# A change to a kernel

A Trainium2 kernel in raw Bass. Each change is traced through the code before it is run; then its result is given, and at the end why.

## The inputs

From the reference program:

~~~python
kernel_name = 'mk_conv_attn_hybrid_d4_conv_nhwc256_r2_a1ea43'
~~~

The reference program's inputs, by name, type and shape:

~~~text
x: float32 [8, 32, 32, 128]
L0_conv_om_kernel: float32 [3, 3, 128, 27]
L0_conv_om_bias: float32 [27]
L0_conv_kernel: float32 [1152, 128]
L0_conv_bias: float32 [1, 1, 1, 128]
L2_attn_Wq: float32 [128, 128]
L2_attn_bq: float32 [128]
L2_attn_Wk: float32 [128, 128]
L2_attn_bk: float32 [128]
L2_attn_Wv: float32 [128, 128]
L2_attn_bv: float32 [128]
L2_attn_Wo: float32 [128, 128]
L2_attn_bo: float32 [128]
L2_ffn_router_w: float32 [8, 128]
L2_ffn_w1: float32 [8, 128, 128]
L2_ffn_b1: float32 [8, 128]
L2_ffn_w2: float32 [8, 128, 128]
L2_ffn_b2: float32 [8, 128]
L3_attn_W_in: float32 [584, 128]
L3_attn_conv_w: float32 [320, 4]
L3_attn_conv_b: float32 [320]
L3_attn_dt_bias: float32 [8]
L3_attn_A_log: float32 [8]
L3_attn_Dp: float32 [8]
L3_attn_gnorm_w: float32 [256]
L3_attn_norm_w: float32 [128]
L3_attn_W_out: float32 [128, 256]
L3_ffn_router_w: float32 [8, 128]
L3_ffn_w1: float32 [8, 341, 128]
L3_ffn_w2: float32 [8, 128, 341]
L3_ffn_w3: float32 [8, 341, 128]
~~~

## The kernel

This version passes the check below. Parts that the changes do not touch are left out, as marked.

~~~python
import math
from contextlib import ExitStack
import numpy as np
import concourse.bass as bass
from concourse import mybir
IMAGES, HEIGHT, WIDTH, C = 8, 32, 32, 128
P = 128
TOK = HEIGHT * WIDTH
NT = TOK // P
ROWS = P // WIDTH
TAPS = 9
OM = 3 * TAPS
GROUP = 4
PADH = HEIGHT + 2
CELL = WIDTH + 2
QUAD = 4 * C
TG = 3
NG = NT * TAPS // TG
PARTS = TAPS // TG
BACK = 32
KEYS = BACK + P
WINDOWS = (4, 16, 32)
NW = len(WINDOWS)
E8 = 8
HEADS, HDIM, STATE = 8, 32, 32
INNER = HEADS * HDIM
XBC = INNER + 2 * STATE
CONVK = 4
ZDT = INNER + HEADS
HID = 341
HTILES = (128, 128, HID - 256)
HALF = 512
UT = NT // 2
RANKS = [int(r) for r in np.round(np.linspace(1.0, TOK - 1, C))]
GN_EPS, LN_EPS, RMS1_EPS, RMS2_EPS = 1e-5, 1e-5, float(np.finfo(np.float32).eps), 1e-5
NEG = -1e30
# ... lines 37 to 39 left out
ORDER = dict(
# ... lines 41 to 128 left out
def rank_groups(k):
    assert all(r // 8 == c for c, r in enumerate(RANKS))
    groups = []
    for c, r in enumerate(RANKS):
        if groups and groups[-1][2] == r % 8 // k:
            groups[-1][1] += 1
        else:
            groups.append([c, 1, r % 8 // k])
    return groups
def build(nc, A, IMGS=IMAGES):
    F32, BF16, I32, U32 = mybir.dt.float32, mybir.dt.bfloat16, mybir.dt.int32, mybir.dt.uint32
    ALU, ACT, AX = mybir.AluOpType, mybir.ActivationFunctionType, mybir.AxisListType
    ctx = ExitStack()
    with ctx:
        def sb(name, shape, dt=F32):
            return ctx.enter_context(nc.sbuf_tensor(name, shape, dt))
# ... lines 145 to 147 left out
        later = sb("later", [P, P])
# ... lines 149 to 151 left out
        band = sb("band", [P, NW, KEYS])
        base = sb("base", [P, 2, NT * TAPS])
        rev = sb("rev", [P, E8])
        eps_ln = sb("eps_ln", [P, 1])
        eps_rms = sb("eps_rms", [P, 1])
        om_w = sb("om_w", [P, TAPS, OM])
        om_b = sb("om_b", [OM, 1])
        conv_w = sb("conv_w", [P, TAPS, C])
        conv_bias = sb("conv_bias", [P, C])
# ... lines 161 to 178 left out
        x_tok = sb("x_tok", [P, NT, C])
        xn_pad = sb("xn_pad", [P, PADH, CELL])
        xn_tok = sb("xn_tok", [P, NT, C])
        x1_tok = xn_tok
# ... lines 183 to 188 left out
        w4 = sb("w4", [P, NT * TAPS, 4])
        gath = sb("gath", [P, 2, TG, QUAD])
        diag = sb("diag", [P, 2, TG * 4, P])
        om_t = diag[0:OM].rearrange("p a n q -> p (a n q)")[:, 0:TOK]
        cols = sb("cols", [P, TAPS, P])
        colf = cols[:].rearrange("p k c -> p (k c)")
        n2 = 2 * NT * TAPS
        def pair(at):
            return colf[:, at * n2:(at + 1) * n2].rearrange("p (d n) -> p d n", d=2)
        pos, posi, cell, gt, wym = pair(0), pair(1).bitcast(I32), pair(2), pair(3), pair(4)
        frac = colf[:, 5 * n2:7 * n2].rearrange("p (s d n) -> p s d n", s=2, d=2)
        yn_t = sb("yn_t", [P, TOK])
        sd = sb("sd", [P, 2, HALF])
        absd = sb("absd", [P, HALF])
        minus = sb("minus", [P, P])
        corr = sb("corr", [P, UT, TOK])
        srt_a = sb("srt_a", [P, UT, TOK])
        srt_b = sb("srt_b", [P, UT, TOK])
        tc = sb("tc", [P, UT, C])
        td = sb("td", [P, UT, C])
# ... lines 209 to 232 left out
        ARENA = 8192
        arena = sb("arena", [P, ARENA])
        used = [0]
        def carve(n, *dims):
            a = arena[:, used[0]:used[0] + n]
            used[0] += n
            assert used[0] <= ARENA, used
            if len(dims) == 2:
                return a.rearrange("p (a b) -> p a b", b=dims[1])
            if len(dims) == 3:
                return a.rearrange("p (a b c) -> p a b c", b=dims[1], c=dims[2])
            return a
# ... lines 245 to 286 left out
        act2 = sb("act2", [P, ACT2_SLOTS, HALF])
        bank = [ctx.enter_context(nc.psum_tensor(f"bank{i}", [P, HALF], F32)) for i in range(8)]
        FB, CB, MB = bank[0:2], bank[2:5], bank[5:8]
        quads = nc.dram_tensor("quads", [CELL * CELL, QUAD], F32, kind="Internal").ap()
        IMG = dict(
            x_in=16, x_t=4, xt_sb=4, gn_mom=4, gn_avg=4, gn_std=2, gn_scale=2, gn_out=6, xn_back=2, xn_tok=2,
            om_done=2, om_t=2, om_ps=1, om_sb=1, sig=1, quad_out=16 * 16, idx=1, w4=1,
            gath0=16 * TG * NG // 2, gath1=16 * TG * NG // 2, diag=NG, colt=NG, cols=NG, conv=NT, x1=NT,
            corr_mm=24, corr_sb=16, sd=1, absd=8, x2_copy=1, out0=16, out1=16, dve_F=17, dve_C0=47, dve_C1=48)
        UNIT = dict(
            corr_used=1, ranked=1,
            ln_v=3, ln_std=3, ln_r=3, ln_u=2, ln_ut=2, ln_utsb=2, qkv=4, qkv_sb=4, score=2, arec=2, masked=2,
            expd=2, probd=2, prob_ps=2, prob_sb=2, ctx_ps=1, ctx_sb=1, att_out=1, t1=1,
            e1_in0=96, e1_in1=96, e1_in2=64, logit=1, g_e=1, g_exp=1, gated=1, gt_ps=1, gt_sb=1, h_ps=E8, gelu=E8, gy=E8, y1_acc=E8,
            y1_ps=E8, t2=1,
            xn3=1, res=1, xn3_ps=1, xn3_t=1, zx_ps=2 * UT, zx_sb=2 * UT, bc_ps=2, bc_sb=2, dt_abs=1, dt_exp=1, dt_w=1,
            dt_ln=1, la=1, ysd=1, xdt=1, cum=1, ecum=1, xdr=1, cbt=1, cbt_sb=1, ds_ps=2, state=2, steps=UT, seg=UT,
            decay=UT, mix=UT, y_ps=UT, yn=UT, rms_sq=UT, rms_std=1, yt_ps=2, yt_sb=2, o_ps=1, t3=1,
            m_ln_v=1, m_std=1, m_r=1, m_u=1, m_ut=1, m_utsb=1, m_logit=1, m_ge=1, m_gexp=1, m_gated=1,
            e2_in0=80 * 4, e2_in1=80 * 4, gate_diag=E8, m_ps=7 * E8, m_sb=4 * E8, hh=3 * E8, y2_ps=3 * E8, out_sb=1,
            dve_S=54, dve_M=18)
        sem = {n: ctx.enter_context(nc.semaphore(n)) for n in (*IMG, *UNIT)}
        loaded = ctx.enter_context(nc.semaphore("loaded"))
        early = ctx.enter_context(nc.semaphore("early"))
        prep = ctx.enter_context(nc.semaphore("prep"))
        n_loads = [0]
        passed = ctx.enter_context(nc.semaphore("passed"))
        def img(name, i, k=None):
            return i * IMG[name] + (IMG[name] if k is None else k)
        def unit(name, i, h, k=None):
            return i * (2 * UNIT[name]) + (h * UNIT[name] + (UNIT[name] if k is None else k))
        def settle(eng):
            eng.sem_inc(passed, 1)
        class Chain:
            def __init__(self, eng, name, first, size):
                self.eng, self.name, self.first, self.size, self.n = eng, name, first, size, 0
            def put(self, ins):
                ins.then_inc(sem[self.name], 1)
                self.n += 1
            def wait(self):
                self.eng.wait_ge(sem[self.name], self.first + self.n)
            def __call__(self, ins):
                self.put(ins)
                self.wait()
            def end(self):
                assert self.n == self.size, (self.name, self.n)
        V, T, SC = nc.vector, nc.tensor, nc.scalar
        SCALE = 1.0 / math.sqrt(C)
        def sp_load(sp):
            for dst, name in ((ident, "c_ident"), (gavg, "c_gavg")):
                sp.dma_start(dst[:], A[name]).then_inc(early, 16)
            def load(dst, src):
                sp.dma_start(dst, src).then_inc(loaded, 16)
                n_loads[0] += 1
            for dst, name in ((tri, "c_tri"), (later, "c_later")):
                load(dst[:], A[name])
            load(tc[:, 0], A["c_future"])
            load(band[:], A["c_band"])
            load(base[:], A["c_base"])
            load(rev[:], A["c_rev"])
            load(om_w[:], A["L0_conv_om_kernel"].rearrange("a b c o -> c (a b) o"))
            load(om_b[:], A["L0_conv_om_bias"].rearrange("(o a) -> o a", a=1))
            load(conv_w[:], A["L0_conv_kernel"].rearrange("(t c) f -> c t f", c=C))
            load(conv_bias[:], A["L0_conv_bias"].rearrange("a b c f -> (a b c f)").partition_broadcast(P))
            for n, w in enumerate("qkvo"):
                load(wqkvo[:, n], A["L2_attn_W" + w])
            for n, w in enumerate("qkv"):
                load(bqk[:, n:n + 1], A["L2_attn_b" + w].rearrange("(c a) -> c a", a=1))
            load(bo_row[:], A["L2_attn_bo"].partition_broadcast(P))
            load(router1[:], A["router1_t"])
            load(router2[:], A["router2_t"])
            load(b1[:], A["b1_t"])
            load(b2[:], A["L2_ffn_b2"])
            load(w_zdt[:], A["w_zdt_t"])
            for k in range(CONVK):
                load(w_xbc[:, k], A["w_xbc_t"])
            load(cb_row[:], A["L3_attn_conv_b"].partition_broadcast(P))
            load(dt_bias[:], A["L3_attn_dt_bias"].partition_broadcast(P))
            load(neg_a[:], A["L3_attn_A_log"].partition_broadcast(P))
            load(dskip[:], A["L3_attn_Dp"].partition_broadcast(P))
            load(gnorm[:], A["gnorm_t"])
            load(rms_w[:], A["L3_attn_norm_w"].rearrange("(c a) -> c a", a=1))
            load(w_out[:], A["w_out_t"])
            load(gath[:].rearrange("p a b q -> p (a b q)")[:, 0:CONVK * XBC],
                 A["conv_w_t"].rearrange("a b -> (a b)").partition_broadcast(P))
        def sp_zero_quads(sp):
            sp.wait_ge(prep, 1)
            flat = quads.rearrange("a b -> (a b)").rearrange("(p n) -> p n", p=P)
            n = flat.shape[1]
            step = UT * TOK
            za = srt_a[:].rearrange("p a b -> p (a b)")
            for o in range(0, n, step):
                w = min(step, n - o)
                sp.dma_start(flat[:, o:o + w], za[:, 0:w]).then_inc(loaded, 16)
                n_loads[0] += 1
        def dve_prep(dve):
            V.memset(srt_a[:], 0.0)
            V.memset(ones[:], 1.0)
            V.memset(xn_pad[:], 0.0)
            V.memset(eps_ln[:], LN_EPS)
            V.memset(eps_rms[:], RMS1_EPS * LN_EPS).then_inc(prep, 1)
        def dve_prep_late(dve):
            dve.wait_ge(early, 16 * 2)
            dve.wait_ge(loaded, 16 * n_loads[0])
            cw = gath[:].rearrange("p a b q -> p (a b q)")[:, 0:CONVK * XBC]
            V.tensor_tensor(w_xbc[:].rearrange("p k c -> p (k c)"), w_xbc[:].rearrange("p k c -> p (k c)"), cw,
                            ALU.mult)
            V.tensor_scalar(bqk[:, 0:1], bqk[:, 0:1], -SCALE, None, ALU.mult)
            V.tensor_copy(ident_h[:], ident[:])
            V.tensor_scalar(minus[:], ident[:], -1.0, None, ALU.mult)
            V.tensor_scalar(tc[:, 1], ones[:], bqk[:, 2:3], None, ALU.mult)
            V.tensor_copy(future_h[:], tc[:, 0]).then_inc(prep, 1)
            yield
            dve.wait_ge(prep, 4)
            V.tensor_tensor(bo_row[:], bo_row[:], CB[0][:, 0:C], ALU.add)
            V.tensor_scalar(neg_a[:], neg_a[:], -1.0, None, ALU.mult).then_inc(prep, 1)
            dve.wait_ge(prep, 5)
            yield
        def act_prep(act):
            act.wait_ge(early, 16 * 2)
            act.wait_ge(loaded, 16 * n_loads[0])
            act.wait_ge(prep, 2)
            SC.activation(neg_a[:], neg_a[:], ACT.Exp).then_inc(prep, 1)
            yield
            act.wait_ge(prep, 5)
            yield
        def pe_prep(pe):
            pe.wait_ge(loaded, 16 * n_loads[0])
            pe.wait_ge(prep, 3)
            T.matmul(CB[0][:, 0:C], tc[:, 1], wqkvo[:, 3], start=True, stop=True).then_inc(prep, 1)
            yield
            pe.wait_ge(prep, 5)
            yield
        def others_prep(eng):
            eng.wait_ge(early, 16 * 2)
            eng.wait_ge(loaded, 16 * n_loads[0])
            eng.wait_ge(prep, 5)
        def rows16(h, dy=1, dx=1):
            return xn_pad[:, 16 * h + dy:16 * h + dy + 16, dx:dx + WIDTH]
        def half4(buf, h):
            return buf[:, 4 * h:4 * h + 4].rearrange("p t c -> p (t c)")
        def flat(buf):
            return buf.rearrange("p t c -> p (t c)")
        def sp_x(sp, i):
            sp.wait_ge(sem["conv"], img("conv", i, 0))
            settle(sp)
            sp.dma_start(x_tok[:], A["x"][bass.ds(i, 1)].rearrange("a (t r) w c -> (a r w) t c", t=NT)).then_inc(sem["x_in"], 16)
        def sp_F(sp, i):
            q = quads.rearrange("(y x) (s c) -> y x s c", x=CELL, c=C)
            sp.wait_ge(sem["xn_tok"], img("xn_tok", i, 2))
            settle(sp)
# ... lines 438 to 441 left out
            for dy in range(2):
                for dx in range(2):
                    for r in range(ROWS):
                        there = q[r + 1 - dy:r + 2 - dy + HEIGHT - ROWS:ROWS, 1 - dx:1 - dx + WIDTH, 2 * dy + dx]
                        sp.dma_start(there.rearrange("t x c -> x t c"),
                                     xn_tok[WIDTH * r:WIDTH * (r + 1)]).then_inc(sem["quad_out"], 16)
                yield
        def pe_gn(pe, i, n, src):
            for h in range(2):
                for t in range(4):
                    ins = T.transpose(FB[h][:, t * P:(t + 1) * P], src[:, 4 * h + t], ident[:])
                ins.then_inc(sem["x_t"], 1)
                yield
            for k in range(2):
                pe.wait_ge(sem["gn_mom"], img("gn_mom", i, 2 * n + k + 1))
                T.matmul(FB[0][:, k:k + 1], gavg[:], mv[:, (0, 4)[k]:(0, 4)[k] + 1], start=True, stop=True).then_inc(sem["gn_avg"], 1)
                yield
# ... lines 459 to 474 left out
        def dve_gn(dve, i, n, link):
# ... lines 476 to 478 left out
            dve.wait_ge(sem["xt_sb"], img("xt_sb", i, 2 * n + 2))
            link(V.bn_stats(bst[:, 1], yn_t[:, HALF:TOK]))
            settle(dve)
            V.bn_aggr(mv[:, 0:2], bst[:]).then_inc(sem["gn_mom"], 1)
            yield
            dve.wait_ge(sem["gn_avg"], img("gn_avg", i, 2 * n + 1))
            link(V.tensor_copy(mv[:, 2:3], FB[0][:, 0:1]))
            link(V.tensor_tensor(mv[:, 3:4], mv[:, 0:1], mv[:, 2:3], ALU.subtract))
            V.scalar_tensor_tensor(mv[:, 4:5], mv[:, 3:4], mv[:, 3:4], mv[:, 1:2], ALU.mult, ALU.add).then_inc(sem["gn_mom"], 1)
            yield
            dve.wait_ge(sem["gn_std"], img("gn_std", i, n + 1))
            link(V.reciprocal(mv[:, 6:7], mv[:, 5:6]))
            V.scalar_tensor_tensor(mv[:, 7:8], mv[:, 2:3], -1.0, mv[:, 6:7], ALU.mult, ALU.mult).then_inc(sem["gn_scale"], 1)
            yield
        def pe_pre(pe, i):
            pe.wait_ge(sem["x_in"], img("x_in", i))
            pe.wait_ge(sem["corr_sb"], img("corr_sb", i, 0))
            yield from pe_gn(pe, i, 0, x_tok)
            for h in range(2):
                pe.wait_ge(sem["gn_out"], img("gn_out", i, 2 * h + 2))
                for t in range(4 * h, 4 * h + 4):
                    ins = T.transpose(FB[h][:, t % 4 * P:(t % 4 + 1) * P], yn_t[:, t * P:(t + 1) * P], ident[:])
                ins.then_inc(sem["xn_back"], 1)
                yield
            if isinstance(i, int) and i == 0:
                yield from pe_prep(pe)
            for h in range(2):
                pe.wait_ge(sem["xn_tok"], img("xn_tok", i, h + 1))
                for k in range(TAPS):
                    ins = T.matmul(FB[h][0:OM, :], om_w[:, k], rows16(h, k // 3, k % 3), start=(k == 0), stop=(k == TAPS - 1))
                    if k == TAPS - 1:
                        ins.then_inc(sem["om_done"], 1)
                    if k % 3 == 2:
                        yield
            pe.wait_ge(sem["om_t"], img("om_t", i))
            settle(pe)
            for t in range(NT):
                ins = T.transpose(FB[0][:, t * OM:(t + 1) * OM], om_t[:, t * P:(t + 1) * P], ident[0:OM, 0:OM])
            ins.then_inc(sem["om_ps"], 1)
            yield
            for g in range(NG):
                t, part = divmod(g, PARTS)
                pe.wait_ge(sem["gath%d" % (g % 2)], img("gath%d" % (g % 2), i, 16 * TG * (g // 2 + 1)))
                pe.wait_ge(sem["diag"], img("diag", i, g + 1))
                q = 4 * t + part
                if q == 0:
                    pe.wait_ge(sem["om_sb"], img("om_sb", i))
                    pe.wait_ge(sem["sig"], img("sig", i))
                elif part == 1:
                    pe.wait_ge(sem["x1"], img("x1", i, t))
                elif part == 0:
                    pe.wait_ge(sem["cols"], img("cols", i, g))
                else:
                    pe.wait_ge(sem["cols"], img("cols", i, g - 1))
                for k in range(TG):
                    for s in range(4):
                        ins = T.matmul(FB[q % 2][:, k * P:(k + 1) * P], gath[:, g % 2, k, s * C:(s + 1) * C],
                                       diag[:, g % 2, 4 * k + s], start=(s == 0), stop=(s == 3))
                ins.then_inc(sem["colt"], 1)
# ... lines 538 to 568 left out
        def act_diag(act, i, g):
            if g >= 2:
                act.wait_ge(sem["colt"], img("colt", i, g - 1))
            w = w4[:, TG * g:TG * (g + 1)].rearrange("p k s -> p (k s)")
            for n in range(4 * TG):
                ins = SC.activation(diag[:, g % 2, n], ident[:], ACT.Copy, scale=w[:, n:n + 1])
                if n % 4 == 3 and n < 4 * TG - 1:
                    yield
            ins.then_inc(sem["diag"], 1)
            yield
        def act_pre(act, i):
            yield from act_gn(act, i, 0)
            for h in range(2):
# ... lines 582 to 585 left out
                yield
            if isinstance(i, int) and i == 0:
                yield from act_prep(act)
            for h in range(2):
                act.wait_ge(sem["om_done"], img("om_done", i, h + 1))
                SC.activation(om_t[:, h * HALF:(h + 1) * HALF], FB[h][0:OM, :], ACT.Identity, bias=om_b[:, 0:1]).then_inc(sem["om_t"], 1)
                yield
            act.wait_ge(sem["om_ps"], img("om_ps", i))
# ... lines 594 to 600 left out
            for g in range(NG):
                t, part = divmod(g, PARTS)
                act.wait_ge(sem["colt"], img("colt", i, g + 1))
                if part == 0 and t:
                    act.wait_ge(sem["conv"], img("conv", i, t))
                SC.activation(cols[:, TG * part:TG * (part + 1)].rearrange("p k c -> p (k c)"),
# ... lines 607 to 617 left out
        def act_corr(act, i, h):
            for t in range(4 * h, 4 * h + 4):
# ... lines 620 to 623 left out
                for k in range(2):
                    act.wait_ge(sem["corr_mm"], img("corr_mm", i, 3 * t + 2 + k))
                    if k == 0 and t % 4 == 0:
                        act.wait_ge(sem["corr_used"], unit("corr_used", i, h, 0))
                    SC.activation(there[:, :, k], FB[1 - k][:].rearrange("p (b w) -> p b w", w=2), ACT.Identity,
                                  scale=0.5 / C).then_inc(sem["corr_sb"], 1)
                    yield
        def dve_pre(dve, i):
            link = Chain(dve, "dve_F", img("dve_F", i, 0), IMG["dve_F"])
            yield from dve_gn(dve, i, 0, link)
            if isinstance(i, int) and i == 0:
                yield from dve_prep_late(dve)
            dve.wait_ge(sem["om_sb"], img("om_sb", i))
            off = oms[:, :, 0:2 * TAPS].rearrange("p t (k d) -> p t k d", d=2)
            for d in range(2):
                ins = V.tensor_tensor(pos[:, d].rearrange("p (t k) -> p t k", k=TAPS),
                                      base[:, d].rearrange("p (t k) -> p t k", k=TAPS), off[:, :, :, d], ALU.add)
            link.put(ins)
            yield
            link.wait()
            link(V.tensor_scalar(pos[:], pos[:], 0.0, float(HEIGHT + 1), ALU.max, ALU.min))
            link(V.tensor_copy(posi[:], pos[:]))
            link.put(V.tensor_copy(cell[:], posi[:]))
# ... lines 647 to 652 left out
            link.wait()
            V.scalar_tensor_tensor(idx[:], cell[:, 0], float(CELL), cell[:, 1], ALU.mult, ALU.add).then_inc(sem["idx"], 1)
            yield
            link(V.tensor_tensor(frac[:, 1], pos[:], cell[:], ALU.subtract))
# ... lines 657 to 673 left out
            dve.wait_ge(sem["corr_sb"], img("corr_sb", i, 0))
            V.tensor_tensor(sd[:, 1], yn_t[:, 0:HALF], yn_t[:, HALF:TOK], ALU.subtract)
            V.tensor_tensor(sd[:, 0], yn_t[:, 0:HALF], yn_t[:, HALF:TOK], ALU.add).then_inc(sem["sd"], 1)
            yield
            link.end()
        def pool_F(pool, i):
# ... lines 680 to 683 left out
            for g in range(NG):
# ... lines 685 to 687 left out
                for k in range(TG):
                    pool.indirect_dma_start(gath[:, g % 2, k], None, quads,
                                            bass.IndirectOffsetOnAxis(idx[:, TG * g + k:TG * g + k + 1], 0)
                                            ).then_inc(sem["gath%d" % (g % 2)], 16)
                yield
        def pe_F(pe, i, tail, head):
            if tail:
                yield from pe_corr(pe, i, 1)
            if head:
                yield from pe_pre(pe, i + 1)
                yield from pe_corr(pe, i + 1, 0)
        def act_F(act, i, tail, head):
            if tail:
                act.wait_ge(sem["ranked"], unit("ranked", i, 0, 0))
                SC.activation(x2_tok[:], x1_tok[:], ACT.Identity).then_inc(sem["x2_copy"], 1)
                yield
                yield from act_corr(act, i, 1)
            if head:
                yield from act_pre(act, i + 1)
                yield from act_corr(act, i + 1, 0)
        def dve_S(dve, i, h):
# ... lines 709 to 712 left out
            def compare(size, src, dst):
                lo, hi = src[:, :, 0:size // 2], src[:, :, size // 2:size]
                V.tensor_tensor(dst[:, :, 0:size // 2], lo, hi, ALU.max)
                yield
                return V.tensor_tensor(dst[:, :, size // 2:size], lo, hi, ALU.min)
            def runs(buf, m):
                return buf[:].rearrange("p g (b m) -> p (g b) m", m=m)
# ... lines 720 to 724 left out
            m = 8
            while m <= TOK:
                if m > 8:
                    link.wait()
# ... lines 729 to 733 left out
                def pairs(buf, k):
                    y = buf[:, :, k:m - k].rearrange("p r (c s k) -> p r c s k", s=2, k=k)
                    return y[:, :, :, 0], y[:, :, :, 1]
                def edges(buf, at, k):
                    return buf.rearrange("p r (c k) -> p r c k", k=k)[:, :, at:m // k - at:m // k - 1 - 2 * at]
                def eighth(buf, e):
                    return buf[:, :, e * m // 8:(e + 1) * m // 8]
                k = m // 4
                while k >= 2:
                    lo, hi = pairs(here, k)
                    out_lo, out_hi = pairs(there, k)
                    link.wait()
                    V.tensor_tensor(out_lo, lo, hi, ALU.max)
                    yield
                    if m == 8:
                        link.put(V.tensor_tensor(hi, lo, hi, ALU.min))
                        yield
                        link.wait()
                        link.put(V.tensor_copy(lo, out_lo))
                        yield
                        break
                    if k == 2:
                        V.tensor_copy(edges(there, 0, 2), edges(here, 0, 2))
                    elif k < m // 4:
                        V.tensor_copy(edges(there, 1, k // 2), edges(here, 1, k // 2))
                    link.put(V.tensor_tensor(out_hi, lo, hi, ALU.min))
                    yield
                    if k == 2:
# ... lines 762 to 764 left out
                    if k == m // 4:
                        for e, a, b in ((1, here, there), (3, there, there), (5, there, here)):
                            lo, hi = eighth(a, e), eighth(b, e + 1)
                            ops = [(e, ALU.max), (e + 1, ALU.min)]
                            for out, side in (reversed(ops) if e == 1 else ops):
# ... lines 770 to 821 left out
        def cell8(buf, block, cnt, at, k):
            return buf[:].rearrange("p g (b e) -> p g b e", e=8)[:, :, block:block + cnt, at:at + k]
        def utile(t):
            return u_t[:, 3 + t * P:3 + (t + 1) * P]
        uall = u_t[:, 3:3 + HALF]
        def row4(row):
            return row.unsqueeze(1).to_broadcast([P, UT, C])
# ... lines 829 to 842 left out
        def act_norm(dst, src, scale, shift):
            for t in range(UT):
                ins = SC.activation(dst[:, t], src[:, t], ACT.Identity, bias=shift[:, t:t + 1], scale=scale[:, t:t + 1])
            return ins
        def transposes(out, src, rows=P):
            for t in range(UT):
                ins = T.transpose(out[0:rows, t * P:(t + 1) * P], src[:, t], ident[:])
            return ins
        def sp_C(sp, i, h):
            for e in range(E8):
                if e >= E1_SLOTS:
                    sp.wait_ge(sem["y1_ps"], unit("y1_ps", i, h, e - E1_SLOTS + 1))
                else:
                    sp.wait_ge(sem["y1_ps"], unit("y1_ps", i, h, 0))
                settle(sp)
                sp.dma_start(e1w[:, e % E1_SLOTS, 0], A["L2_ffn_w1"][e]).then_inc(sem["e1_in%d" % (e % E1_SLOTS)], 16)
                sp.dma_start(e1w[:, e % E1_SLOTS, 1], A["L2_ffn_w2"][e]).then_inc(sem["e1_in%d" % (e % E1_SLOTS)], 16)
                yield
        def pe_C(pe, i, h):
            yield from pe_att(pe, i, h)
            yield from pe_moe1(pe, i, h)
            yield from pe_ssm(pe, i, h)
        def act_C(act, i, h):
            yield from act_att(act, i, h)
            yield from act_moe1(act, i, h)
            yield from act_ssm(act, i, h)
        def dve_C(dve, i, h):
            link = Chain(dve, "dve_C%d" % h, img("dve_C%d" % h, i, 0), IMG["dve_C%d" % h])
            yield from dve_att(dve, i, h, link)
            yield from dve_moe1(dve, i, h, link)
            yield from dve_ssm(dve, i, h, link)
            link.end()
# ... lines 875 to 930 left out
        def act_ln(act, i, h, n, src):
            act.wait_ge(sem["ln_v"], unit("ln_v", i, h, n + 1))
            SC.activation(lnsd[:, 0, 0], lnmv[:, :, 1], ACT.Sqrt, bias=eps_ln[:, 0:1]).then_inc(sem["ln_std"], 1)
            yield
            act.wait_ge(sem["ln_r"], unit("ln_r", i, h, n + 1))
            act_norm(u, src, lnsd[:, 1, 0], nmr[:, 0]).then_inc(sem["ln_u"], 1)
            yield
        def dve_ln(dve, i, h, n, src, link):
            stats(dve, link, src, lnst, lnmv, "ln_v")
            yield
            dve.wait_ge(sem["ln_std"], unit("ln_std", i, h, n + 1))
            link(V.reciprocal(lnsd[:, 1, 0], lnsd[:, 0, 0]))
            V.scalar_tensor_tensor(nmr[:, 0], lnmv[:, :, 0], -1.0, lnsd[:, 1, 0], ALU.mult, ALU.mult).then_inc(sem["ln_r"], 1)
            yield
        def act_att(act, i, h):
# ... lines 946 to 960 left out
            act.wait_ge(sem["qkv"], unit("qkv", i, h, 3))
            SC.activation(flat(v_tok), CB[0][:], ACT.Identity).then_inc(sem["qkv_sb"], 1)
            yield
            act.wait_ge(sem["qkv"], unit("qkv", i, h, 4))
            if h == 0:
                SC.activation(v_halo[:], CB[0][0:BACK, HALF - P:HALF], ACT.Identity)
            SC.activation(flat(v_past)[0:BACK], CB[0][0:BACK, :], ACT.Identity).then_inc(sem["qkv_sb"], 1)
            yield
            for p in range(2):
# ... lines 970 to 991 left out
            act.wait_ge(sem["att_out"], unit("att_out", i, h))
            SC.activation(flat(tb), CB[0][:], ACT.Identity).then_inc(sem["t1"], 1)
            yield
        def dve_att(dve, i, h, link):
            dve.wait_ge(sem["ranked"], unit("ranked", i, h))
            yield from dve_ln(dve, i, h, 0, tc, link)
            for p in range(2):
                dve.wait_ge(sem["score"], unit("score", i, h, p + 1))
                s = CB[1 + p][:].rearrange("p (t k) -> p t k", t=2)[:, :, 0:KEYS]
                link(V.tensor_tensor(sm[:, 2 * p:2 * p + 2], s.unsqueeze(2).to_broadcast([P, 2, NW, KEYS]),
                                     band[:].unsqueeze(1).to_broadcast([P, 2, NW, KEYS]), ALU.add))
                V.tensor_reduce(nmax[:, 2 * p:2 * p + 2], sm[:, 2 * p:2 * p + 2], AX.X, ALU.min).then_inc(sem["masked"], 1)
                yield
            for p in range(2):
                dve.wait_ge(sem["expd"], unit("expd", i, h, p + 1))
                V.reciprocal(arec[:, 2 * p:2 * p + 2], asum[:, 2 * p:2 * p + 2]).then_inc(sem["arec"], 1)
                yield
        def dve_route(dve, i, h, logits, rows, gl, gp, gv, oh, gates, link, sums, name_e, name_x):
            def ex8(row):
                return rows[:, row].unsqueeze(2).to_broadcast([P, UT, E8])
# ... lines 1012 to 1086 left out
        def act_moe1(act, i, h):
# ... lines 1088 to 1097 left out
            def gate_y(e):
                act.wait_ge(sem["y1_ps"], unit("y1_ps", i, h, e + 1))
                if e >= 2:
                    act.wait_ge(sem["y1_acc"], unit("y1_acc", i, h, e - 1))
                for t in range(UT):
                    ins = SC.activation(gated_y[:, e % 2, t * P:(t + 1) * P], CB[2][:, t * P:(t + 1) * P], ACT.Copy,
                                        scale=gates[:, t, e:e + 1])
                ins.then_inc(sem["gy"], 1)
# ... lines 1106 to 1114 left out
            act.wait_ge(sem["y1_acc"], unit("y1_acc", i, h))
            SC.activation(flat(td[:]), CB[0][:], ACT.Identity).then_inc(sem["t2"], 1)
            yield
        def dve_moe1(dve, i, h, link):
            dve.wait_ge(sem["t1"], unit("t1", i, h))
            yield from dve_ln(dve, i, h, 1, tb, link)
            dve.wait_ge(sem["logit"], unit("logit", i, h))
            for last in dve_route(dve, i, h, CB[2][:, 0:UT * E8].rearrange("p (t e) -> p t e", e=E8), gsm, gl, gp, gv, oh1, gates, link,
                                  False, "g_e", "g_exp"):
                if last is not None:
                    last.then_inc(sem["gated"], 1)
                yield
        def heads(ap):
            return ap.rearrange("p (h d) -> p h d", d=HDIM)
        def hb(ap, n=HDIM):
            return ap.unsqueeze(2).to_broadcast([ap.shape[0], HEADS, n])
        def heads4(ap):
            return ap.rearrange("p t (h d) -> p t h d", d=HDIM)
        def hb4(ap):
            return ap.unsqueeze(3).to_broadcast([P, UT, HEADS, HDIM])
# ... lines 1135 to 1180 left out
            def seg(c):
                pe.wait_ge(sem["steps"], unit("steps", i, h, c + 1))
                if c:
                    pe.wait_ge(sem["decay"], unit("decay", i, h, c))
                else:
                    pe.wait_ge(sem["state"], unit("state", i, h))
                    pe.wait_ge(sem["cbt_sb"], unit("cbt_sb", i, h))
                for n in range(2):
                    T.matmul(CB[n][:], ident_h[:], future_h[:].unsqueeze(1).to_broadcast([P, 4, P]), start=True, stop=False)
                    ins = T.matmul(CB[n][:], later[:], steps[:, n * HALF:(n + 1) * HALF], start=False, stop=True)
                ins.then_inc(sem["seg"], 1)
# ... lines 1192 to 1270 left out
            def build_steps(c):
                if c:
                    act.wait_ge(sem["seg"], unit("seg", i, h, c))
                for n in range(HEADS):
                    ins = SC.activation(steps[:, n * P:(n + 1) * P], tri[:], ACT.Copy, scale=la[:, c, n:n + 1])
                ins.then_inc(sem["steps"], 1)
            def square(t):
                act.wait_ge(sem["yn"], unit("yn", i, h, t + 1))
                SC.activation(zs[:, t], ys[:, t], ACT.Square, accum_out=rms[:, 0, t:t + 1]).then_inc(sem["rms_sq"], 1)
# ... lines 1280 to 1415 left out
        def pe_M(pe, i, h):
            pe.wait_ge(sem["m_u"], unit("m_u", i, h))
            pe.wait_ge(sem["out_sb"], unit("out_sb", i, h, 0))
            transposes(MB[0], mu).then_inc(sem["m_ut"], 1)
            T.matmul(MB[2][:], ident[:], flat(tm[:, h]), start=True, stop=False)
            yield
            pe.wait_ge(sem["m_utsb"], unit("m_utsb", i, h))
# ... lines 1423 to 1426 left out
            def bank_free(n):
                e, k = divmod(n - 2, 7)
                if n < 2:
                    return
                if k in (2, 4, 6):
                    pe.wait_ge(sem["hh"], unit("hh", i, h, 3 * e + k // 2))
                else:
                    pe.wait_ge(sem["m_sb"], unit("m_sb", i, h, 4 * e + (k + 1) // 2 + 1))
            def gate_u(e):
                n = 7 * e
                pe.wait_ge(sem["gate_diag"], unit("gate_diag", i, h, e + 1))
                bank_free(n)
                for t in range(UT):
                    ins = T.matmul(MB[n % 2][:, t * P:(t + 1) * P], mu[:, t], gate_diag[:, t * P:(t + 1) * P],
                                   start=True, stop=True)
                ins.then_inc(sem["m_ps"], 1)
            def y_part(n):
                e, k = divmod(n, 3)
                m = HTILES[k]
                pe.wait_ge(sem["hh"], unit("hh", i, h, n + 1))
                for t in range(UT):
                    ins = T.matmul(MB[2][:, t * P:(t + 1) * P], act2[0:m, n % ACT2_SLOTS, t * P:(t + 1) * P],
                                   e2w[0:m, e % 2, W2 + k * C:W2 + (k + 1) * C], start=False,
                                   stop=(n == 3 * E8 - 1 and t == UT - 1))
                ins.then_inc(sem["y2_ps"], 1)
            gate_u(0)
            yield
            for n in range(3 * E8 + LAG2):
# ... lines 1455 to 1469 left out
                if n >= LAG2:
                    y_part(n - LAG2)
                    yield
                if n < 3 * E8 and k == 2 and e + 1 < E8:
                    gate_u(e + 1)
                    yield
        def act_M(act, i, h):
# ... lines 1477 to 1488 left out
            def gate_diag_of(e):
                if e:
                    act.wait_ge(sem["m_ps"], unit("m_ps", i, h, 7 * (e - 1) + 1))
                for t in range(UT):
                    ins = SC.activation(gate_diag[:, t * P:(t + 1) * P], ident[:], ACT.Copy, scale=mgates[:, t, e:e + 1])
                ins.then_inc(sem["gate_diag"], 1)
            def gate_u(e):
                act.wait_ge(sem["m_ps"], unit("m_ps", i, h, 7 * e + 1))
                SC.activation(gated_u[:], MB[7 * e % 2][:], ACT.Identity).then_inc(sem["m_sb"], 1)
# ... lines 1498 to 1502 left out
            for n in range(3 * E8):
# ... lines 1504 to 1510 left out
                yield
                if k == 1 and e < E8 - 1:
                    gate_diag_of(e + 1)
                    yield
                if k == 2 and e < E8 - 1:
                    gate_u(e + 1)
                    yield
            act.wait_ge(sem["y2_ps"], unit("y2_ps", i, h))
            SC.activation(flat(tm[:, h]), MB[2][:], ACT.Identity).then_inc(sem["out_sb"], 1)
            yield
        def dve_M(dve, i, h):
# ... lines 1522 to 1544 left out
        def weave(eng, name, kind, gens):
            for letter in ORDER[name + kind]:
                next(gens[letter])
            for gen in gens.values():
                assert next(gen, "end") == "end"
        def both(*gens):
            for gen in gens:
                yield from gen
        def kind_of(first, sort, second):
            return {(1, 0, 0): "_fill", (1, 1, 0): "_early", (1, 1, 1): "_full", (0, 1, 1): "_late", (0, 0, 1): "_drain"}[
                (int(first), int(sort), int(second))]
        def run(eng, body, start=None):
            body(-1, True, False, False)
            body(0, True, True, False)
            body(1, True, True, True)
            for i in range(2, IMGS - 1):
                body(i, True, True, True)
            body(IMGS - 1, False, True, True)
            body(IMGS, False, False, True)
        def second_of(make, eng, i, sort, second):
            if second and sort:
                return both(make(eng, i - 1, 1), make(eng, i, 0))
            if second:
                return make(eng, i - 1, 1)
            if sort:
                return make(eng, i, 0)
            return both()
        def experts_of(make, eng, i, second):
            return both(make(eng, i - 1, 0), make(eng, i - 1, 1)) if second else both()
        block = ctx.enter_context(nc.Block())
        @block.sync
        def _(sp):
            sp_x(sp, 0)
            sp_load(sp)
            sp_zero_quads(sp)
            others_prep(sp)
            def body(i, first, sort, second, more=True):
                weave(sp, "SP", kind_of(first, sort, second),
                      dict(F=sp_first(sp, i, first, more), C=second_of(sp_C, sp, i, sort, second), M=experts_of(sp_M, sp, i, second)))
            def sp_first(sp, i, first, more):
                if first:
                    yield from sp_F(sp, i + 1)
                    if more:
                        sp_x(sp, i + 2)
                    yield
            body(-1, True, False, False)
            body(0, True, True, False)
            body(1, True, True, True)
            for i in range(2, IMGS - 2):
                body(i, True, True, True)
            body(IMGS - 2, True, True, True, False)
            body(IMGS - 1, False, True, True)
            body(IMGS, False, False, True)
            for h in range(2):
                sp.wait_ge(sem["out%d" % h], 16 * IMGS)
        @block.scalar
        def _(act):
            act.wait_ge(prep, 1)
            def body(i, first, sort, second):
                weave(act, "ACT", kind_of(first, sort, second),
                      dict(F=act_F(act, i, sort, first), C=second_of(act_C, act, i, sort, second), M=experts_of(act_M, act, i, second)))
            run(act, body)
        @block.vector
        def _(dve):
            dve_prep(dve)
            def body(i, first, sort, second):
                weave(dve, "DVE", kind_of(first, sort, second),
                      dict(F=dve_pre(dve, i + 1) if first else both(),
                           S=both(dve_S(dve, i, 0), dve_S(dve, i, 1)) if sort else both(),
                           C=second_of(dve_C, dve, i, sort, second), M=experts_of(dve_M, dve, i, second)))
            run(dve, body)
        @block.gpsimd
        def _(pool):
            others_prep(pool)
            def body(i, first, sort, second):
                if first:
                    for _ in pool_F(pool, i + 1):
                        pass
            run(pool, body)
        @block.tensor
        def _(pe):
            pe.wait_ge(early, 16 * 2)
            def body(i, first, sort, second):
                weave(pe, "PE", kind_of(first, sort, second),
                      dict(F=pe_F(pe, i, sort, first), C=second_of(pe_C, pe, i, sort, second), M=experts_of(pe_M, pe, i, second)))
            run(pe, body)
def constants():
# ... lines 1632 to 1634 left out
    band = np.stack([np.where((key <= q) & (key > q - w), 0.0, -NEG) for w in WINDOWS], 1)
    tok = np.arange(TOK).reshape(NT, P).T[:, :, None]
    tap = np.arange(TAPS)[None, None, :]
    ys, xs = tok // WIDTH + tap // 3, tok % WIDTH + tap % 3
    return dict(
        c_ident=np.eye(P, dtype=f), c_gavg=((k // GROUP == j // GROUP) / GROUP).astype(f),
        c_tri=(k <= j).astype(f), c_later=(k > j).astype(f),
        c_future=np.where(j < k, NEG, 0.0).astype(f), c_band=band.astype(f),
        c_base=np.stack([ys.reshape(P, -1), xs.reshape(P, -1)], 1).astype(f),
        c_rev=np.broadcast_to(E8 - np.arange(E8), (P, E8)).astype(f),
  )
def layouts(a):
# ... lines 1647 to 1649 left out
    out = {n: t(a[n]) for n in (
        "x", "L0_conv_om_kernel", "L0_conv_om_bias", "L0_conv_kernel", "L0_conv_bias", "L2_attn_Wq", "L2_attn_bq",
        "L2_attn_Wk", "L2_attn_bk", "L2_attn_Wv", "L2_attn_bv", "L2_attn_Wo", "L2_attn_bo", "L2_ffn_w1", "L2_ffn_w2",
        "L2_ffn_b2", "L3_attn_conv_b", "L3_attn_dt_bias", "L3_attn_A_log", "L3_attn_Dp", "L3_attn_norm_w")}
# ... lines 1654 to 1663 left out
def kernel(**inputs):
    import concourse.bacc as _bacc
    from concourse.bass_utils import run_bass_kernel_spmd as _run
    arrays = {**constants(), **layouts({n: np.asarray(v) for n, v in inputs.items()})}
    nc = _bacc.Bacc("TRN2", target_bir_lowering=False, num_devices=1)
    A = {n: nc.dram_tensor(n, a.shape, mybir.dt.from_np(a.dtype), kind="ExternalInput").ap()
         for n, a in arrays.items()}
    A["out"] = nc.dram_tensor("out", (IMAGES, HEIGHT, WIDTH, C), mybir.dt.float32, kind="ExternalOutput").ap()
    build(nc, A)
    r = _run(nc, [arrays], core_ids=[0])
    return r.results[0]["out"]
~~~

## The check

Each version is built for the chip and then run in the instruction-level simulator with its race detector on. The run must end, and the outputs must be finite and agree with the reference within bounds. A version can fail by a data race, a semaphore race, a deadlock, NaN or inf, wrong values, a read of memory that it has not written, or a refusal by the build. The simulator fills memory that was never written with NaN and refuses most reads of bytes that still belong to an earlier tile.

## Change 1, to the kernel above

~~~diff
--- before.py
+++ after.py
@@ -308,6 +308,8 @@
         sem = {n: ctx.enter_context(nc.semaphore(n)) for n in (*IMG, *UNIT)}
         loaded = ctx.enter_context(nc.semaphore("loaded"))
         early = ctx.enter_context(nc.semaphore("early"))
+        offs_in = ctx.enter_context(nc.semaphore("offs_in"))
+        frame = ctx.enter_context(nc.semaphore("frame"))
         prep = ctx.enter_context(nc.semaphore("prep"))
         n_loads = [0]
         passed = ctx.enter_context(nc.semaphore("passed"))
@@ -335,6 +337,9 @@
         def sp_load(sp):
             for dst, name in ((ident, "c_ident"), (gavg, "c_gavg")):
                 sp.dma_start(dst[:], A[name]).then_inc(early, 16)
+            sp.dma_start(om_w[:], A["L0_conv_om_kernel"].rearrange("a b c o -> c (a b) o")).then_inc(offs_in, 16)
+            sp.dma_start(om_b[:], A["L0_conv_om_bias"].rearrange("(o a) -> o a", a=1)).then_inc(offs_in, 16)
+            sp.dma_start(base[:], A["c_base"]).then_inc(offs_in, 16)
             def load(dst, src):
                 sp.dma_start(dst, src).then_inc(loaded, 16)
                 n_loads[0] += 1
@@ -342,10 +347,7 @@
                 load(dst[:], A[name])
             load(tc[:, 0], A["c_future"])
             load(band[:], A["c_band"])
-            load(base[:], A["c_base"])
             load(rev[:], A["c_rev"])
-            load(om_w[:], A["L0_conv_om_kernel"].rearrange("a b c o -> c (a b) o"))
-            load(om_b[:], A["L0_conv_om_bias"].rearrange("(o a) -> o a", a=1))
             load(conv_w[:], A["L0_conv_kernel"].rearrange("(t c) f -> c t f", c=C))
             load(conv_bias[:], A["L0_conv_bias"].rearrange("a b c f -> (a b c f)").partition_broadcast(P))
             for n, w in enumerate("qkvo"):
@@ -371,14 +373,15 @@
                  A["conv_w_t"].rearrange("a b -> (a b)").partition_broadcast(P))
         def sp_zero_quads(sp):
             sp.wait_ge(prep, 1)
-            flat = quads.rearrange("a b -> (a b)").rearrange("(p n) -> p n", p=P)
-            n = flat.shape[1]
-            step = UT * TOK
             za = srt_a[:].rearrange("p a b -> p (a b)")
-            for o in range(0, n, step):
-                w = min(step, n - o)
-                sp.dma_start(flat[:, o:o + w], za[:, 0:w]).then_inc(loaded, 16)
-                n_loads[0] += 1
+            rows = quads.rearrange("(y x) q -> y (x q)", x=CELL)
+            for lo, hi in ((0, 1), (HEIGHT, HEIGHT + 2)):
+                n = (hi - lo) * CELL * QUAD // P
+                flat = rows[lo:hi].rearrange("y n -> (y n)").rearrange("(p n) -> p n", p=P)
+                sp.dma_start(flat, za[:, 0:n]).then_inc(frame, 16)
+                n = (hi - lo) * QUAD
+                sp.dma_start(rows[1:HEIGHT, lo * QUAD:hi * QUAD], za[0:HEIGHT - 1, 0:n]).then_inc(frame, 16)
+            sp.wait_ge(frame, 16 * 4)
         def dve_prep(dve):
             V.memset(srt_a[:], 0.0)
             V.memset(ones[:], 1.0)
@@ -386,6 +389,7 @@
             V.memset(eps_ln[:], LN_EPS)
             V.memset(eps_rms[:], RMS1_EPS * LN_EPS).then_inc(prep, 1)
         def dve_prep_late(dve):
+            dve.wait_ge(offs_in, 16 * 3)
             dve.wait_ge(early, 16 * 2)
             dve.wait_ge(loaded, 16 * n_loads[0])
             cw = gath[:].rearrange("p a b q -> p (a b q)")[:, 0:CONVK * XBC]
@@ -403,6 +407,7 @@
             dve.wait_ge(prep, 5)
             yield
         def act_prep(act):
+            act.wait_ge(offs_in, 16 * 3)
             act.wait_ge(early, 16 * 2)
             act.wait_ge(loaded, 16 * n_loads[0])
             act.wait_ge(prep, 2)
@@ -501,7 +506,7 @@
                 ins.then_inc(sem["xn_back"], 1)
                 yield
             if isinstance(i, int) and i == 0:
-                yield from pe_prep(pe)
+                pe.wait_ge(offs_in, 16 * 3)
             for h in range(2):
                 pe.wait_ge(sem["xn_tok"], img("xn_tok", i, h + 1))
                 for k in range(TAPS):
@@ -510,6 +515,8 @@
                         ins.then_inc(sem["om_done"], 1)
                     if k % 3 == 2:
                         yield
+            if isinstance(i, int) and i == 0:
+                yield from pe_prep(pe)
             pe.wait_ge(sem["om_t"], img("om_t", i))
             settle(pe)
             for t in range(NT):
@@ -1577,7 +1584,6 @@
             sp_x(sp, 0)
             sp_load(sp)
             sp_zero_quads(sp)
-            others_prep(sp)
             def body(i, first, sort, second, more=True):
                 weave(sp, "SP", kind_of(first, sort, second),
                       dict(F=sp_first(sp, i, first, more), C=second_of(sp_C, sp, i, sort, second), M=experts_of(sp_M, sp, i, second)))
~~~

### Trace

1. Hunks in order.
 - Semaphores `offs_in` and `frame` are added.
 - `sp_load`: `om_w`, `om_b` and `base` move from `loaded` to `offs_in`, 16 each.
 - `sp_zero_quads`: the full clear of DRAM `quads`, counted on `loaded`, becomes four DMAs on `frame` with an SP wait for 64.
 - `dve_prep_late` and `act_prep` gain `wait_ge(offs_in, 48)`.
 - `pe_pre`: `pe_prep` moves from before the om matmuls to after them; `pe.wait_ge(offs_in, 16 * 3)` takes its old place.
 - The sync block drops `others_prep(sp)`, which held waits on `early`, `loaded` and `prep` 5.

2. Semaphore budget. `IMG` holds 35 names and `UNIT` about 90. With `loaded`, `early`, `prep`, `passed` and the two new ones the total is about 131, and the Trainium skill gives 256 per NeuronCore. No SBUF tensor is added.

3. `offs_in`. Three DMAs share it, and every wait asks for 48, the full sum, so no partial count can satisfy a wait. The readers are the om matmuls (`om_w`, after PE's wait), the `bias=om_b[:, 0:1]` activation (after `act_prep`) and the `base` additions (after `dve_prep_late`). All three engines wait first. `ident` is covered by PE's opening `early` wait.

4. `loaded`. `n_loads[0]` is a Python count, complete when the sync block has been traced, before the scalar, vector, gpsimd and tensor blocks. Its value shrinks by the three moved loads and the old zero DMAs, and the increments shrink by the same number. The targets stay reachable.

5. Does the new clear still cover every `quads` byte that the gather can read? `quads` is [1156, 512], that is 34 x 34 cells of four C-wide parts. The writes go to `q[r + 1 - dy:...:ROWS, 1 - dx:1 - dx + WIDTH, 2 * dy + dx]`.
 - For dy=0, r=0..3, y runs over 1..32; for dy=1 it is 0..31. For dx=0, x runs over 1..32; for dx=1 it is 0..31.
 - Never written by an image: y in {0, 33} for dy=0, y in {32, 33} for dy=1, x in {0, 33} for dx=0, x in {32, 33} for dx=1. The union is y or x in {0, 32, 33}.
 - The new clear, first trip (0, 1): row 0 complete, then rows 1..31 at column 0. Second trip (32, 34): rows 32 and 33 complete, then rows 1..31 at columns 32 and 33.
 - Each cell in the union is covered. Interior cells y, x in 1..31 are written in all four parts by each image. No NaN cell remains, even for clamped positions 0 and 33.

6. Shapes of the four DMAs. `rows` is [34, 17408]. Trip one: n = 1*34*512/128 = 136, a contiguous 17408 elements viewed as [128, 136], against `za[:, 0:136]`. Its column DMA is [31, 512] against `za[0:31, 0:512]`. Trip two: n = 272, giving [128, 272]; its column DMA is [31, 1024] against `za[0:31, 0:1024]`. `za` is 4096 wide. Row pairs merge because the row step 17408 equals the row length. All sides agree and stay in bounds, and partitions are in dim 0 on the SBUF side.

7. Do the clears race with the image writes? Row 0 is both cleared and, for dy=1, written by image 0. SP issues the clears, then `sp.wait_ge(frame, 16 * 4)`, and only then enters `sp_F`. 64 is the full sum of four, and the Trainium skill says the full increment means the data has landed. The four clears are mutually disjoint: rows 0, 32 and 33 against rows 1..31 at separate columns.

8. Does the gather, or the sort's reuse of `srt_a`, lose its order? Pool formerly waited through `loaded`. Now the order runs frame, SP wait, `quad_out` DMAs, pool. The wait at the head of `pool_F` is left out; image 0's gather needs `quad_out` in any version, since those DMAs were never in `loaded`. For `srt_a`, DVE no longer waits for the clear DMAs that read it. Its next visible use is `dve_S`, whose opening lines are left out; it sorts `corr`, produced by `act_corr` after all `colt`, after `gath0`/`gath1`, after the gathers, after `quad_out`, after `frame`. The first sort is in body 0, after body -1 has traced `dve_pre`. That chain closes the write-after-read.

9. PE's moved prep. Does an om matmul read `xn_pad` borders before the memset is ordered? Formerly `prep` 3 preceded it. Now PE waits `xn_tok`. PE has also waited `gn_mom`, incremented by DVE's `bn_aggr`, which DVE queues after `dve_prep`, and DVE passed a `link` wait of its own in between. ACT also starts with `act.wait_ge(prep, 1)`, which is incremented by the memset after `xn_pad`'s. The lines of `act_pre` around `xn_tok` are left out, yet the border memset is ordered by the visible chain.

10. Deadlock. ACT enters `act_prep` after its normalised-tile loop, before reading the om banks. It needs `prep` 2 from DVE, then 5. DVE reaches `dve_prep_late` after `dve_gn`, which needs only statistics, and raises 2. ACT raises 3. PE runs the om matmuls into `FB[0]` and `FB[1]`, needing `xn_tok` and `offs_in`, neither of which depends on `prep` beyond 1. Then PE meets 3, raises 4, DVE raises 5, and ACT continues to `om_done` and `om_t`. PE then meets `om_t` 2. No wait points back. The prep matmul writes `CB[0]`, a bank apart from FB, and DVE reads it after `prep` 4.

11. Weave counts. `pe_prep` still yields twice within the same F generator, so the string lengths hold; in body -1 only F has content on PE. The added waits add no yield.

12. Removed SP waits. After `sp_F(0)`, SP calls `sp_x(sp, 1)`, which waits `conv` at 8: image 0's convolution complete. That convolution depends on pool gathers, which follow `others_prep(pool)` and hence `loaded` and `prep` 5. So all later expert loads in `sp_C` and `sp_M` remain behind the preparation. `sp_F(0)` itself reads only `xn_tok`, behind `xn_tok` 2; lines 438 to 441 are left out.

13. Weighing. The riskiest new access is the partial clear of `quads`, with its reuse of `srt_a`; the cell union in step 5 and `sp.wait_ge(frame, 16 * 4)` ahead of the `quad_out` DMAs close it. What stays open is only the hidden head of `pool_F` and of `dve_S`. The forecast is a pass.

Verdict before the run: it passes the check (chance of passing: 90 in 100).

### Result

The version passed the check. It also gave the right result on a Trainium2 chip.

## Why change 1 passed

A near version failed with a data race:

~~~text
RaceCondition: Single-core race (core 0)
WRITE(quads) without proper synchronization with prior op WRITE(quads) that updates frame to 16, but this WRITE only waited on frame >= 0. Both are SDMA packets (numbered per (queue, engine) ring, over the whole run, in the order their producers registered them): prior is packets on HWDGE queue of SP (qSPDynamicHW) engines 0,1,2,3,4,5,6,7,8,9,10,11,12,13,14,15 (#38 on engine 0); current is packets on HWDGE queue of SP (qSPDynamicHW) engines 0,1 (#39 on engine 0): same ring (engine 0), but no packet from #38 up to (not including) #39 carries DMB or WB, and a bit on the later packet itself order [cut]
[cut]
~~~

From that version to this one:

~~~diff
--- before.py
+++ after.py
@@ -381,5 +381,5 @@
                 sp.dma_start(flat, za[:, 0:n]).then_inc(frame, 16)
                 n = (hi - lo) * QUAD
-                sp.dma_start(rows[:, lo * QUAD:hi * QUAD], za[0:PADH, 0:n]).then_inc(frame, 16)
+                sp.dma_start(rows[1:HEIGHT, lo * QUAD:hi * QUAD], za[0:HEIGHT - 1, 0:n]).then_inc(frame, 16)
             sp.wait_ge(frame, 16 * 4)
         def dve_prep(dve):
~~~

The four clears of `quads` are issued back to back from SP, and only `sp.wait_ge(frame, 16 * 4)` follows them. No wait separates one from the next, so they must not share a byte.

The row DMAs take rows 0, 32 and 33 whole. The column DMAs use `rows[1:HEIGHT, lo * QUAD:hi * QUAD]`, rows 1 to 31 at columns 0, 32 and 33. These sets are disjoint, and together they cover every cell with y or x in {0, 32, 33}, the ones an image leaves partly unwritten.

The near version used `rows[:, ...]` with `za[0:PADH, 0:n]`, so its first column DMA also wrote cell (0, 0), which the row 0 DMA writes. The message names that pair: the prior write takes `frame` to 16 on engines 0 to 15, and the current one runs on engines 0 and 1. That fits 34 rows, whose largest divisor up to 16 is 2, by the Trainium skill's DMA page.

The rule comes from the message, and the same page agrees: two DMAs through one engine are not ordered. Both writes store zeros, so that overlap would likely not change values on a chip (not run).

The final wait for 64 keeps the image writes behind all four clears.

The trace in hindsight. The forecast was right. Steps 5 and 7 decided it: coverage of the border union, then "The four clears are mutually disjoint", which is exactly what the near version lacked.

Step 13 is false in "What stays open is only the hidden head of `pool_F` and of `dve_S`": step 10 also rested on the increments of `xn_tok`, which are not printed, and step 12 left lines 438 to 441 of `sp_F` open. Step 9 is loose in "the memset after `xn_pad`'s": the increment is on the memset of `eps_rms`, the second after that of `xn_pad`.

The recounted numbers hold: 35 names and 90 names give 131 semaphores, and the clears are 136 and 272 wide.

The run shows no race on `srt_a` or `xn_pad`, no NaN from an uncleared cell and no deadlock from the moved `pe_prep`.

To carry over. When one whole clear is split into several DMAs issued without waits between them, check both that their regions are disjoint and that their union still covers every cell later read but not otherwise written.
